# A change to a kernel

A Trainium2 kernel in raw Bass. Each change is traced through the code before it is run; then its result is given, and at the end why.

## The inputs

The reference program's inputs, by name, type and shape:

~~~text
L0_attn_a_x: float32 [4, 1024, 128]
L0_attn_a_W_kv_down: float32 [128, 128]
L0_attn_a_W_k_up: float32 [128, 128]
L0_attn_a_W_v_up: float32 [128, 128]
L0_attn_a_W_q: float32 [128, 128]
L0_attn_a_W_q_rope: float32 [128, 32]
L0_attn_a_W_k_rope: float32 [128, 32]
L0_attn_a_W_o: float32 [128, 128]
L0_attn_b_Wq: float32 [128, 128]
L0_attn_b_Wk: float32 [128, 128]
L0_attn_b_Wv: float32 [128, 128]
L0_ffn_router_w: float32 [8, 128]
L0_ffn_w1: float32 [8, 128, 512]
L0_ffn_b1: float32 [8, 512]
L0_ffn_w2: float32 [8, 512, 128]
L0_ffn_b2: float32 [8, 128]
~~~

## The kernel

This version passes the check below. Parts that the changes do not touch are left out, as marked.

~~~python
from contextlib import ExitStack
import concourse.bass as bass
from concourse import mybir
F32 = mybir.dt.float32
BF16 = mybir.dt.bfloat16
F32R = mybir.dt.float32r
I32, U32 = mybir.dt.int32, mybir.dt.uint32
ALU = mybir.AluOpType
ACT = mybir.ActivationFunctionType
AX = mybir.AxisListType
P = 128
B, T, D = 4, 1024, 128
NC = T // P
HALF = 512
NHALF = T // HALF
CPH = HALF // P
HD = 8
GH = 4
NG = D // HD // GH
STEPS = B * NG
DR = 32
NE, HID = 8, 512
# ... lines 23 to 31 left out
PRIME = 2
# ... lines 33 to 36 left out
def mk_program(nc, x_in, w_kv_down, w_k_up, w_v_up, w_q, w_q_rope, w_k_rope, w_o, wq_b, wk_b, wv_b,
               router_w, w1, b1, w2, b2, cos2, sin2, out):
    ctx = ExitStack()
    with ctx:
# ... lines 41 to 46 left out
        def sem(name, primed=True):
            names[0] += 1
            if primed and spare_sems:
                made = spare_sems.pop()
            else:
                made = ctx.enter_context(nc.semaphore(f"{name}_{names[0]}"))
            (fresh if primed else bare).append(made)
            return made
# ... lines 55 to 68 left out
        ident = sb("ident", [P, P])
# ... lines 70 to 72 left out
        wa = sb("wa", [P, 5, D])
# ... lines 74 to 84 left out
        y_all = v_all
# ... lines 86 to 105 left out
        bank = [pb(f"bank{i}") for i in range(4)]
# ... lines 107 to 112 left out
        def load():
# ... lines 114 to 116 left out
            with nc.Block() as block:
                @block.sync
                def _(e):
# ... lines 120 to 141 left out
                def _(e):
# ... lines 143 to 172 left out
                def _(e):
# ... lines 174 to 180 left out
                def _(e):
# ... lines 182 to 216 left out
        class Norm:
            def __init__(self, buf):
                self.xn_buf = [buf(f"xn{i}", [P, NC, D]) for i in range(2)]
                self.xnT_buf = [buf(f"xnT{i}", [P, T]) for i in range(2)]
                self.stats, self.lnv = buf("stats", [P, B * NC, 6]), buf("lnv", [P, 5, B * NC])
                self.var, self.std = sem("ln_var"), sem("ln_std")
                self.xn, self.tr, self.ev = sem("ln_xn"), sem("ln_tr"), sem("ln_ev")
                self.ch = sem("ln_chain")
# ... lines 225 to 247 left out
            def vector(self, e, b, par):
                e.wait_ge(self.tr, PRIME + (b - 1) * NHALF)
                for c in range(NC):
                    at = bass.ds(b * NC + c, 1)
                    ins = e.tensor_scalar(self.xn_buf[par][:, c, :], x_sb[:, at, :].rearrange("p o d -> p (o d)"),
                                          self.lnv[:, 2, at], self.lnv[:, 0, at], ALU.subtract, ALU.mult)
                    if c % CPH == CPH - 1:
                        ins.then_inc(self.xn, 1)
            def tensor(self, e, b, par):
                for h in range(NHALF):
                    e.wait_ge(self.ev, PRIME + (b - 1) * NHALF + h + 1)
                    e.wait_ge(self.xn, PRIME + b * NHALF + h + 1)
                    for c in range(CPH):
                        ins = e.transpose(bank[h][:, c * P:(c + 1) * P], self.xn_buf[par][:, h * CPH + c, :], ident[:, :])
                    ins.then_inc(self.tr, 1)
# ... lines 263 to 268 left out
        def project(latent, ahead_of):
            buf, give_back = of_phase()
            ln = Norm(buf)
            two = range(2)
# ... lines 273 to 286 left out
            with nc.Block() as block:
                @block.tensor
                def _(e):
# ... lines 290 to 328 left out
                def _(e):
# ... lines 330 to 366 left out
                def _(e):
                    ln.vector_stats(e)
                    ln.vector(e, 0, 0)
                    def body(b, par, ahead):
# ... lines 371 to 383 left out
                        if latent:
                            for h in range(NHALF):
# ... lines 386 to 391 left out
                                e.tensor_tensor(rot[h][:, 0, :], rot[h][:, 1, :], rot[h][:, 2, :], ALU.add).then_inc(s_rr, 1)
# ... lines 393 to 397 left out
                def _(e):
# ... lines 399 to 408 left out
                def _(e):
# ... lines 410 to 433 left out
        class CausalStacks:
            NBUF = 3
            def __init__(self, buf):
                self.q, self.k = [], []
                self.s_one = sem("causal_ones", False)
                self.s_in = [[sem(f"causal_stack{i}{J}", False) for J in range(NHALF)] for i in range(self.NBUF)]
                self.grow(buf)
# ... lines 441 to 467 left out
        def attend_causal(stacks, results):
            scale = float((HD + DR) ** -0.5)
            LEAD, NBUF = 27, stacks.NBUF
            FIRST, SECOND = 8, 16
            NP = FIRST + SECOND
            LAST = STEPS * NP
# ... lines 474 to 480 left out
            s_oev, s_ot, s_y, s_ych = sem("o_ev"), sem("o_turned"), sem("y"), sem("y_chain")
# ... lines 482 to 486 left out
            vst = [buf(f"vst{i}", [P, NC, GH, 32]) for i in range(2)]
            pT = buf("pT", [P, NPB, HALF])
            mx = [buf(f"mx{i}", [P, GH * CPH]) for i in range(2)]
            mx2 = [buf(f"mx2{i}", [P, 2, GH * CPH]) for i in range(2)]
# ... lines 491 to 504 stand in the diff
                s, n = divmod(t, NP)
                return 2 * s + (n >= FIRST)
            def unit(u):
                H = half_of(u // 2)
                kc, j = divmod(u - 2 * begins(H), GH)
                return H // 2, H % 2, kc, j, max(0, (kc - H % 2 * CPH) * P)
            def score_at(w):
                G = half_of(w)
                n = w - begins(G)
                if G % 2 == 0:
                    j, c = divmod(n, 2)
                    return G, j, [(2 * c, 0, (2 * c + 1) * P, True), (2 * c + 1, 0, (2 * c + 2) * P, True)]
                j, c = divmod(n, CPH)
                return G, j, [(c, 0, HALF, False), (c, 1, (c + 1) * P, True)]
            def spare_of(w):
                G, j, sides = score_at(w)
                return next((side * HALF + HALF - P for side, (_, _, width, _) in enumerate(sides) if width < HALF), None)
# ... lines 522 to 534 left out
            with nc.Block() as block:
                @block.tensor
                def _(e):
# ... lines 538 to 542 left out
                    def score(w, side):
                        G, j, sides = score_at(w)
                        c, kh, width, diag = sides[side]
                        at, col = G // 2 % NBUF, side * HALF
# ... lines 547 to 552 left out
                    def turn_max(w):
                        G, col = turns[w]
                        return e.transpose(wide[w % 2][0:2 * GH * CPH, col:col + P], mx2[G % 2][:, :, :].rearrange("p i m -> p (i m)"),
                                           ident[:, :])
                    def weigh(quad, half):
                        for i in range(GH):
# ... lines 559 to 561 left out
                            qs = slice(mid, HALF) if half else slice(q0, mid)
                            ins = e.matmul(bank[2 + J][32 * j:32 * (j + 1), qs], vst[s % 2][:, kc, j, :], pT[:, u % NPB, qs],
                                           start=(kc == 0 and half == 0), stop=(kc == (J + 1) * CPH - 1 and half == 1),
# ... lines 565 to 574 stand in the diff
                                e.wait_ge(s_row[H % 2], (H // 2 + 1) * 16)
                            if u >= 2:
                                e.wait_ge(s_p, PRIME + u - 1)
                            t_score(u)
                        if scores:
                            if w == begins(half_of(w)):
                                e.wait_ge(stacks.s_in[w // NP % NBUF][half_of(w) % 2], stacks.loaded(w // NP))
# ... lines 582 to 596 left out
                        if w == LAST + 2:
                            e.wait_ge(s_m2, PRIME + 2 * STEPS)
                            e.wait_ge(s_sf, LAST - 1)
                            turn_max(LAST).then_inc(s_s, 1)
                        if 0 <= t - 3 < LAST and t % 2:
# ... lines 602 to 604 left out
                            if (t - 3) % NP == 0:
                                e.wait_ge(s_vs, PRIME + (t - 3) // NP + 1)
                            if t - 3 == begins(half_of(t - 3)) and half_of(t - 3) >= 2:
                                e.wait_ge(s_y, PRIME + half_of(t - 3) - 1)
                                if half_of(t - 3) % 2 == 0 and half_of(t - 3) // 2 - 1 in LENT:
# ... lines 610 to 614 left out
                        if t - 3 in ends:
                            H = ends[t - 3]
                            e.wait_ge(s_oev, PRIME + H + 1)
# ... lines 618 to 626 stand in the diff
                        G, col = turns[w]
# ... lines 628 to 634 stand in the diff
                            G, j, ((c, _, left, _), (d, _, right, _)) = score_at(w)
                            e.wait_ge(s_s, w + 1)
# ... lines 637 to 650 left out
                        if t - 4 in ends:
                            H = ends[t - 4]
                            e.wait_ge(s_ot, PRIME + H + 1)
                            if H >= 1:
                                e.wait_ge(s_y, PRIME + H)
                            o = bank[2 + H % 2][:, :].rearrange("p (c j r) -> p c j r", c=CPH, j=GH)
                            e.reciprocal(rsum[:, :, :, :], o[:, :, :, HD:HD + 1]).then_inc(s_ych, 1)
                            e.wait_ge(s_ych, PRIME + H + 1)
                            dst = y_all[:, H // 2 // NG, H // 2 % NG, H % 2 * CPH:(H % 2 + 1) * CPH, :]
                            e.tensor_tensor(dst.rearrange("p c (j d) -> p c j d", j=GH), o[:, :, :, 0:HD],
                                            rsum[:, :, :, :].broadcast_to([P, CPH, GH, HD]), ALU.mult).then_inc(s_y, 1)
                        if t - 2 in step_at:
                            next(steps)
                            if t - 2 in last_of:
                                e.sem_inc(s_lent, 1)
                        if t in step_at:
# ... lines 667 to 673 stand in the diff
                                q0 = unit(u)[4]
                                e.wait_ge(s_st, PRIME + u + 1)
                                if u >= NPB:
                                    e.wait_ge(s_pv, PRIME + (u // GH - 1) * GH)
                                e.activation(pT[:, u % NPB, q0:HALF], bank[u % 2][:, q0:HALF], ACT.Exp, scale=scale).then_inc(s_p, 1)
                        if t - 1 in ends:
# ... lines 680 to 683 left out
                            e.activation(o_sb[:, :], bank[2 + H % 2][:, :], ACT.Copy).then_inc(s_oev, 1)
                        if t - 2 in step_at:
                            next(steps)
                @block.gpsimd
                def _(e):
# ... lines 689 to 695 left out
                        e.memset(v[:, :, :, HD:HD + 1], 1.0).then_inc(s_vz, 1)
                        e.wait_ge(s_vz, PRIME + n + 3)
# ... lines 698 to 709 stand in the diff
                            e.wait_ge(s_p, PRIME + (quad + 1) * GH)
                            tiles = pT[:, quad * GH % NPB:quad * GH % NPB + GH, q0:q0 + P]
# ... lines 712 to 726 left out
                        if t - 4 in ends:
                            H = ends[t - 4]
                            if H % 2 and H // 2 + 2 < STEPS:
                                s = H // 2 + 2
                                e.wait_ge(s_pv, PRIME + 2 * begins(H + 1))
                                e.tensor_copy(vst[s % 2][:, :, :, 0:HD],
                                              v_all[:, s // NG, s % NG, :, :].rearrange("p c (j d) -> p c j d", j=GH)).then_inc(s_vs, 1)
                @block.sync
                def _(e):
# ... lines 736 to 739 left out
                    for s in range(STEPS - NBUF):
                        e.wait_ge(s_st, PRIME + 2 * NP * (s + 1))
                        stacks.load(e, s + NBUF)
                    for i in range(2):
                        e.wait_ge(s_row[i], STEPS * 16)
                    for b in range(2):
                        e.wait_ge(routed.xn, PRIME + 2 * (b + 1))
# ... lines 747 to 751 left out
        class PlainStacks:
            NBUF = 3
            def __init__(self, buf):
                self.q = [buf(f"q_st{i}", [P, 2, T], BF16) for i in range(self.NBUF)]
                self.k = [buf(f"k_st{i}", [P, 2, T], BF16) for i in range(self.NBUF)]
                self.s_one = sem("plain_ones", False)
                self.s_in = [sem(f"plain_stack{i}", False) for i in range(self.NBUF)]
# ... lines 759 to 765 left out
            def head_rows(self, dst, t, s, r):
                rows = qk_dram[t].rearrange("n b (g d j) t -> n (b g) d j t", g=NG, j=GH)
                which, n = [pair[t] for pair in PAIRS], 0
                while n < len(which):
# ... lines 770 to 776 left out
                    part = rows[which[n]:which[n] + (1 if step == 0 else count), s, :, 2 * r:2 * r + 2, :]
                    if step == 0:
                        part = part.broadcast_to([count, HD, 2, T])
# ... lines 780 to 789 left out
        def attend_plain(stacks, results):
            scale = float(HD ** -0.5)
            LEAD, NP, NBUF = 26, 16, stacks.NBUF
# ... lines 793 to 800 left out
            s_oev, s_ot, s_y, s_ych = sem("o_ev"), sem("o_turned"), sem("y"), sem("y_chain")
# ... lines 802 to 812 left out
            join = JoinPlain(0)
            routed = Router(buf, 0, wide[1][:, HALF:2 * HALF], wide[0][:, HALF:2 * HALF], results)
# ... lines 815 to 837 left out
            with nc.Block() as block:
                @block.tensor
                def _(e):
# ... lines 841 to 862 left out
                    steps = in_turn(join.tensor(e), routed.tensor(e))
# ... lines 864 to 914 left out
                def _(e):
                    steps = by_step(in_turn(join.vector(e), routed.vector(e)))
                    for t in range(-LEAD, LAST + 8):
# ... lines 918 to 930 left out
                        if H is not None:
                            e.wait_ge(s_ot, PRIME + H + 1)
                            if H >= 1:
                                e.wait_ge(s_y, PRIME + H)
# ... lines 935 to 938 left out
                            e.tensor_tensor(dst.rearrange("p c (j d) -> p c j d", j=GH), o[:, :, :, 0:HD],
                                            rsum[:, :, :, :].broadcast_to([P, CPH, GH, HD]), ALU.mult).then_inc(s_y, 1)
                        if t == BEGIN:
                            e.wait_ge(s_y, PRIME + 4 * NG)
                        if t >= BEGIN:
                            next(steps, None)
                    drain(steps)
                @block.scalar
                def _(e):
                    steps = in_turn(join.scalar(e), routed.scalar(e))
                    for t in range(-LEAD, LAST + 8):
                        if 0 <= t < LAST:
                            for u in (2 * t, 2 * t + 1):
# ... lines 952 to 954 left out
                                e.activation(pT[:, u % NPB, :], bank[u % 2][:, :], ACT.Exp, scale=scale).then_inc(s_p, 1)
                        H = ends_half(t, 1)
                        if H is not None:
                            e.wait_ge(s_pv, PRIME + (H + 1) * NP * 2)
                            if H >= 1:
                                e.wait_ge(s_ot, PRIME + H)
                            e.activation(o_sb[:, :], bank[2 + H % 2][:, :], ACT.Copy).then_inc(s_oev, 1)
                        G = turns_max(t)
                        if G is not None:
# ... lines 964 to 966 left out
                            e.activation(nmp[G % 2][:, :], bank[2 + G % 2][0:GH * 3 * CPH, 0:P], ACT.Copy).then_inc(s_m, 1)
                        if t >= BEGIN:
                            next(steps, None)
                    drain(steps)
                @block.gpsimd
                def _(e):
# ... lines 973 to 981 left out
                    for t in range(-LEAD, LAST + 8):
                        H = ends_half(t, 3)
                        if H is not None and H % 2 and H // 2 + 2 < STEPS:
                            s = H // 2 + 2
                            e.wait_ge(s_pv, PRIME + (H + 1) * NP * 2)
                            e.tensor_copy(vst[s % 2][:, :, :, 0:HD],
                                          v_all[:, s // NG, s % NG, :, :].rearrange("p c (j d) -> p c j d", j=GH)).then_inc(s_vs, 1)
                        G = turns_max(t)
                        if G is not None:
# ... lines 991 to 993 left out
                            whole, part = mxw[G % 2], mx3[G % 2]
                            e.tensor_copy(part[:, :, 0, :], whole[:, :, :]).then_inc(s_mch, 1)
                            e.wait_ge(s_mch, PRIME + 3 * G + 1)
                            e.tensor_tensor(mxr[:, :, :], whole[:, :, :], part[:, :, 0, :], ALU.subtract).then_inc(s_mch, 1)
                            e.wait_ge(s_mch, PRIME + 3 * G + 2)
                            e.tensor_copy(part[:, :, 1, :], mxr[:, :, :]).then_inc(s_mch, 1)
                            e.wait_ge(s_mch, PRIME + 3 * G + 3)
                            e.tensor_tensor(part[:, :, 2, :], mxr[:, :, :], part[:, :, 1, :], ALU.subtract).then_inc(s_m3, 1)
                @block.sync
                def _(e):
# ... lines 1004 to 1006 left out
                    for t in range(-LEAD, LAST + 8):
                        G = turns_max(t)
                        if G is not None:
                            e.wait_ge(s_m, PRIME + G + 1)
                            s, J = divmod(G, 2)
# ... lines 1012 to 1016 left out
                        if H is not None and H % 2 and H // 2 + NBUF < STEPS:
                            e.wait_ge(s_st, PRIME + (H + 1) * NP * 2)
                            stacks.load(e, H // 2 + NBUF)
                    for i in range(2):
                        e.wait_ge(s_row[i], PRIME + STEPS * 64)
                    for b in range(2):
                        e.wait_ge(routed.xn, PRIME + 2 * (b + 1))
                        e.dma_start(xn_dram[0][b * T:(b + 1) * T, :].rearrange("(c p) d -> p c d", p=P), routed.xn_buf[b][:, :, :]
                                    ).then_inc(s_rows, 16)
                    e.wait_ge(s_rows, PRIME + 32)
# ... lines 1027 to 1081 stand in the diff
                self.h, self.add = h, sem("added")
            def gpsimd(self, e):
                return iter(())
            def tensor(self, e):
                for b in range(2):
                    yield
            def scalar(self, e):
                for b in range(2):
                    yield
            def vector(self, e):
                for b in range(2):
                    for g in range(NG):
                        at = 2 * self.h + b
                        rows = x_sb[:, at * NC:(at + 1) * NC, g * 32:(g + 1) * 32]
                        e.tensor_tensor(rows, rows, y_all[:, at, g, :, :], ALU.add).then_inc(self.add, 1)
                    if b:
                        self.added(e)
                    yield
                    yield
            def added(self, e):
                e.wait_ge(self.add, PRIME + 2 * NG)
# ... lines 1103 to 1106 left out
        def drain(steps):
            for _ in steps:
                pass
        def in_turn(*parts):
            for part in parts:
                yield from part
        class Router:
            STEPS = 30
            def __init__(self, buf, h, side, counts, kept):
                self.h, self.side = h, side
                self.stats, self.lnv = buf(f"stats{h}", [P, 2 * NC, 6]), buf(f"lnv{h}", [P, 5, 2 * NC])
                self.xn_buf = [buf(f"xn{h}{i}", [P, NC, D]) for i in range(2)]
                self.xnT = [buf(f"xnT{h}{i}", [P, HALF]) for i in range(2)]
                self.m = buf(f"row_max{h}", [P, 2 * NC])
                self.prob = buf(f"prob{h}", [P, NC, 2, NE])
                self.byrow = buf(f"byrow{h}", [P, P])
                self.count, self.count2 = buf(f"count{h}", [P, 3], BF16), buf(f"count2{h}", [P, 2], BF16)
                self.found, self.taken = kept["found"] if kept else buf(f"found{h}", [P, 1], I32), buf(f"taken{h}", [P, 1], I32)
                self.trials, self.passes = buf(f"trials{h}", [P, 3], I32), buf(f"passes{h}", [P, 3])
                self.digit, self.tail = buf(f"digit{h}", [P, 1]), buf(f"tail{h}", [P, 8])
                self.mask, self.tie, self.scan = (buf(f"{n}{h}", [P, P]) for n in ("mask", "tie", "scan"))
                self.last_one = kept["last_one"] if kept else buf(f"last_one{h}", [P, P])
                self.gate = kept["gate"] if kept else buf(f"gate{h}", [P, P])
                self.last_tok = kept["last_tok"] if kept else buf(f"last_tok{h}", [R, 1], U32)
                self.both, self.slot, self.gres = buf(f"both{h}", [P, P]), buf(f"slot{h}", [P, P]), buf(f"gres{h}", [P, NC, R])
                self.ch, self.var, self.std = sem("chain"), sem("ln_var"), sem("ln_std")
                self.xn, self.tr, self.ev, self.lg = sem("ln_xn"), sem("ln_tr"), sem("ln_ev"), sem("logits")
                self.sub, self.exp, self.pr, self.t = sem("max_off"), sem("exp"), sem("prob"), sem("prob_turned")
                self.cnt, self.tot, self.g, self.gt = sem("counted"), sem("totalled"), sem("slots_gates"), sem("slots_gates_turned")
                self.last_sum, self.last_at = sem("last_sum"), sem("last_at")
                self.known = sem("gates_known")
                self.logits = counts[:, 0:CPH * NE].rearrange("p (c e) -> p c e", c=CPH)
                self.totals = counts[:, CPH * NE:CPH * NE + 16]
            def xn_of(self, q, c):
                return self.xn_buf[q // 2][:, (q % 2) * CPH + c, :]
            def vector(self, e):
# ... lines 1143 to 1168 left out
                e.tensor_tensor(lnv[:, 3, :], lnv[:, 1, :], lnv[:, 3, :], ALU.add).then_inc(self.var, 1)
# ... lines 1170 to 1227 left out
                e.tensor_tensor_scan(scan, tie, tie, 0.0, ALU.add, ALU.max).then_inc(self.cnt, 1)
# ... lines 1229 to 1242 left out
                e.scalar_tensor_tensor(self.slot[:, :], scan, tail[:, 4:5], mask, ALU.add, ALU.mult).then_inc(self.g, 1)
# ... lines 1244 to 1256 left out
                e.tensor_reduce(tail[:, 5:6], self.both[:, :], AX.X, ALU.add).then_inc(self.last_sum, 1)
# ... lines 1258 to 1262 left out
            def scalar(self, e):
                yield
                e.wait_ge(self.var, PRIME + 1)
                e.activation(self.lnv[:, 4, :], self.lnv[:, 3, :], ACT.Sqrt).then_inc(self.std, 1)
                yield
                for q in range(4):
                    e.wait_ge(self.tr, PRIME + q + 1)
                    e.activation(self.xnT[q % 2][:, :], self.side[:, :], ACT.Copy).then_inc(self.ev, 1)
                    yield
                    yield
                rows = self.prob.rearrange("p c b e -> p (c b e)")
                e.wait_ge(self.sub, PRIME + 1)
                e.activation(rows, rows, ACT.Exp).then_inc(self.exp, 1)
                for i in range(10, self.STEPS):
                    yield
            def tensor(self, e):
                yield
                yield
                for q in range(4):
                    e.wait_ge(self.xn, PRIME + q + 1)
                    for c in range(CPH):
                        ins = e.transpose(self.side[:, c * P:(c + 1) * P], self.xn_of(q, c), ident[:, :])
                    ins.then_inc(self.tr, 1)
                    yield
                    e.wait_ge(self.ev, PRIME + q + 1)
                    for c in range(CPH):
                        ins = e.matmul(self.logits[:, c, :], self.xnT[q % 2][:, c * P:(c + 1) * P], rwt[:, :], start=True, stop=True)
                    ins.then_inc(self.lg, 1)
                    yield
                yield
                e.wait_ge(self.pr, PRIME + 1)
                e.transpose(self.side[:, 0:P], self.prob.rearrange("p c b e -> p (c b e)"), ident[:, :]).then_inc(self.t, 1)
                yield
                for i in range(NDIGIT):
                    e.wait_ge(self.cnt, PRIME + i + 1)
                    e.matmul(self.totals[:, 0:3], same_row[:, :], self.count[:, :], start=True, stop=True).then_inc(self.tot, 1)
                    yield
                e.wait_ge(self.cnt, PRIME + NDIGIT + 1)
                e.matmul(self.totals[:, 4:6], same_row[:, :], self.count2[:, :], start=True, stop=True)
                e.matmul(self.totals[:, 6:8], row_earlier[:, :], self.count2[:, :], start=True, stop=True).then_inc(self.tot, 1)
                yield
                e.wait_ge(self.g, PRIME + 2)
                e.transpose(self.side[:, 0:P], self.slot[:, :], ident[:, :])
                e.transpose(self.side[:, P:2 * P], self.gate[:, :], ident[:, :]).then_inc(self.gt, 1)
                yield
                e.wait_ge(self.last_sum, PRIME + 1)
                e.matmul(self.totals[:, 8:9], same_rowf[:, :], self.tail[:, 5:6], start=True, stop=True).then_inc(self.tot, 1)
                yield
        def ffn(last, first_half):
            buf, give_back = of_phase()
# ... lines 1313 to 1319 stand in the diff
            gsl = [buf(f"gsl{i}", [P, NMH, 1]) for i in range(4)]
            xg = [buf(f"xg{i}", [P, NMH, D]) for i in two]
            yg = [buf(f"yg{i}", [P, NMH, D]) for i in two]
            xgT = [buf(f"xgT{i}", [P, HALF]) for i in two]
            hT = buf("hT", [P, KH, HALF])
            xl, xlT = [buf(f"xl{h}", [R, D]) for h in two], [buf(f"xlT{h}", [P, 2, NE]) for h in two]
            hl, ylT = buf("hl", [P, KH, 2]), [buf(f"ylT{h}", [P, NC, 2, NE]) for h in two]
            yl_blk = [buf(f"yl_blk{h}", [P, 4, D]) for h in two]
            s_base, s_w, s_rows = [sem(f"base_out{h}") for h in two], [sem(f"weights{ex}") for ex in range(NE)], sem("rows_out")
            s_pick, s_pk, s_f, s_fch, s_ix, s_gk = (sem(n) for n in ("picks", "picks_read", "slot_facts", "facts_chain", "indices", "gates"))
            s_g = [sem(f"gathered{i}", False) for i in two]
            s_gl = [sem(f"last_gathered{h}", False) for h in two]
            s_sc = [sem(f"added{b}", False) for b in two]
            s_tr, s_xev, s_h, s_a = sem("turned"), sem("turned_ev"), sem("hidden"), sem("gelu")
            s_y, s_yev, s_yl = sem("expert_out"), sem("gated"), sem("last_out")
            s_lt, s_ltev, s_ylT, s_ylr, s_blk = (sem(n) for n in ("last_turned", "last_ev", "last_kept", "last_by_row", "last_blocks"))
            s_fin, s_add = sem("bias"), sem("bias_added")
            s_back, s_out = [sem(f"back{h}") for h in two], sem("out")
# ... lines 1338 to 1340 left out
            y_ps = bank[2]
# ... lines 1342 to 1352 left out
            with nc.Block() as block:
                @block.sync
                def _(e):
# ... lines 1356 to 1383 left out
                def _(e):
# ... lines 1385 to 1399 left out
                    def scatter(n):
# ... lines 1401 to 1403 left out
                        for b in two:
                            if n >= 1:
                                e.wait_ge(s_sc[b], 32 * n)
                            for m in (2 * b, 2 * b + 1):
                                e.indirect_dma_start(acc_dram[n // NE], bass.IndirectOffsetOnAxis(ap=idx[n % 4][:, m:m + 1], axis=0),
                                                     yg[n % 2][:, m, :], None, compute_op=ALU.add).then_inc(s_sc[b], 16)
                    drain(join.gpsimd(e))
                    e.wait_ge(s_primed, 1 + last)
# ... lines 1412 to 1422 left out
                def _(e):
# ... lines 1424 to 1435 left out
                    def turn_last(h):
                        e.wait_ge(s_gl[h], 16)
                        e.wait_ge(s_xev, PRIME + h * NE)
                        e.transpose(bank[0][:, 0:R], xl[h][:, :], ident[0:R, 0:R]).then_inc(s_lt, 1)
                        e.wait_ge(s_ltev, PRIME + h + 1)
                    def turn_out(h):
                        e.wait_ge(s_ylT, PRIME + h + 1)
                        e.transpose(yl_ps, ylT[h].rearrange("p c b e -> p (c b e)"), ident[:, :]).then_inc(s_ylr, 1)
# ... lines 1444 to 1453 left out
                                 start=False, stop=True, tile_position=(2 * R * r, 0), skip_group_check=True).then_inc(s_fin, 1)
                    e.wait_ge(s_primed, 1 + last)
# ... lines 1456 to 1462 stand in the diff
                        h, ex = divmod(n, NE)
                        if ex == 0:
# ... lines 1465 to 1467 left out
                        for m in range(NMH):
                            ins = e.transpose(bank[0][:, m * P:(m + 1) * P], xg[n % 2][:, m, :], ident[:, :])
# ... lines 1470 to 1478 left out
                        for k in range(KH):
                            tile_free(n * TILES + k)
# ... lines 1481 to 1488 stand in the diff
                            read_slots(NE)
                        if n == NE:
# ... lines 1491 to 1498 left out
                        for m in range(NMH):
                            for k in range(KH):
# ... lines 1501 to 1508 stand in the diff
                        if n == NE:
                            e.wait_ge(s_blk, PRIME + 1)
# ... lines 1511 to 1522 left out
                @block.scalar
                def _(e):
# ... lines 1525 to 1531 stand in the diff
                        if ex == 0:
                            e.wait_ge(s_lt, PRIME + h + 1)
                            e.activation(xlT[h].rearrange("p b e -> p (b e)"), bank[0][:, 0:R], ACT.Copy).then_inc(s_ltev, 1)
# ... lines 1535 to 1537 left out
                        e.activation(xgT[n % 2][:, :], bank[0][:, :], ACT.Copy).then_inc(s_xev, 1)
                        advance(other, n, 0)
                        for k in range(KH):
                            if k == 0:
                                e.wait_ge(s_y, PRIME + n)
# ... lines 1543 to 1545 left out
                        if n == 0:
                            drain(added)
# ... lines 1548 to 1557 left out
                def _(e):
# ... lines 1559 to 1568 left out
                    def index(n):
# ... lines 1570 to 1573 left out
                        e.tensor_tensor(idxf[:, :], fsb[:, :, 0], fsb[:, :, 1], ALU.add).then_inc(s_fch, 1)
                        e.tensor_tensor(gpart[:, :], fsb[:, :, 2], fsb[:, :, 3], ALU.add).then_inc(s_fch, 1)
                        if n >= 4:
                            for b in two:
# ... lines 1578 to 1580 left out
                        e.tensor_tensor(gsl[n % 4][:, :, 0], gpart[:, :], fsb[:, :, 4], ALU.add).then_inc(s_gk, 1)
                    def blocks(h):
                        e.wait_ge(s_yl, PRIME + NE * (h + 1))
                        e.tensor_copy(ylT[h][:, :, :, :], ylT_ps.rearrange("p e (o b) -> p o b e", o=1).broadcast_to([P, NC, 2, NE])
# ... lines 1585 to 1590 left out
                    def add_bias(h, q):
                        e.wait_ge(s_back[h], PRIME + 32)
                        e.wait_ge(s_fin, PRIME + 4 * h + q + 1)
                        rows = x_sb[:, h * 2 * NC:(h + 1) * 2 * NC, :].rearrange("p (b r c) d -> p r c b d", b=2, c=2)[:, q]
                        e.tensor_tensor(rows, fin_bank[h][q].rearrange("p (c b d) -> p c b d", c=2, b=2), rows, ALU.add).then_inc(s_add, 1)
                    other, added = by_step(half[1].vector(e)), by_step(join.vector(e))
                    pick(0)
# ... lines 1598 to 1604 stand in the diff
                    for n in range(UNITS):
                        h, ex = divmod(n, NE)
                        advance(other, n, 0)
# ... lines 1608 to 1611 left out
                        elif n == NE:
                            index(NE + 1)
                            pick(NE + 2)
                            index(NE + 2)
# ... lines 1616 to 1624 stand in the diff
                        if n == 0:
                            drain(added)
                        advance(other, n, 2)
                        advance(other, n, 3)
                        if n == 6:
                            drain(other)
                        e.wait_ge(s_y, PRIME + n + 1)
                        if n >= 2:
                            for b in two:
                                e.wait_ge(s_sc[b], 32 * (n - 1))
                        e.wait_ge(s_gk, PRIME + n + 1)
                        e.tensor_tensor(yg[n % 2][:, :, :], y_ps[:, :].rearrange("p (m d) -> p m d", m=NMH),
                                        gsl[n % 4][:, :, :].broadcast_to([P, NMH, D]), ALU.mult).then_inc(s_yev, 1)
# ... lines 1638 to 1644 left out
        misc, side = wide[1][:, 0:HALF], wide[1][:, HALF:2 * HALF]
        load()
        buf, give_back = of_phase()
        causal_stacks = CausalStacks(buf)
        project(True, causal_stacks)
        routed = attend_causal(causal_stacks, kept)
        give_back()
        ffn(False, routed)
        buf, give_back = of_phase()
        plain_stacks = PlainStacks(buf)
        project(False, plain_stacks)
        routed = attend_plain(plain_stacks, kept)
# ... lines 1657 to 1667 left out
def kernel(**inputs):
# ... lines 1669 to 1675 left out
    for name, a in named:
        arrays[f"in_{name}"] = a
        args.append(nc.dram_tensor(f"in_{name}", a.shape, mybir.dt.from_np(a.dtype), kind="ExternalInput").ap())
    args.append(nc.dram_tensor("out_0", (B, T, D), F32, kind="ExternalOutput").ap())
# ... lines 1680 to 1682 left out
~~~

## The check

Each version is built for the chip and then run in the instruction-level simulator with its race detector on. The run must end, and the outputs must be finite and agree with the reference within bounds. A version can fail by a data race, a semaphore race, a deadlock, NaN or inf, wrong values, a read of memory that it has not written, or a refusal by the build. The simulator fills memory that was never written with NaN and refuses most reads of bytes that still belong to an earlier tile.

## Change 1, to the kernel above

~~~diff
--- before.py
+++ after.py
@@ -491,14 +491,21 @@
             nmp = [buf(f"nmp{i}", [2 * GH * CPH, P], F32R) for i in range(2)]
             o_sb = buf("o_sb", [P, HALF])
             rsum = buf("rsum", [P, CPH, GH, 1])
-            join = JoinProjected(buf, 0, bank[2][:, :], bank[2][:, :], True)
-            routed = Router(buf, 0, bank[2][:, :], bank[2][:, HALF - 2 * CPH * NE:HALF], results)
+            stage = [buf(f"stage{i}", [P, NC, D]) for i in range(2)]
+            stT = [buf(f"stT{i}", [P, HALF]) for i in range(2)]
+            lent = bank[2][:, :]
+            joins = []
+            for b in range(3):
+                joins.append(JoinProjected(b, stage[b % 2], stT, lent, lent, joins[-1] if joins else None))
+            routed = Router(buf, 0, lent, lent[:, HALF - 2 * CPH * NE:HALF], results)
             s_rows, s_lent = sem("rows_out"), sem("bank_lent", False)
-            LENT = {8: (13, 15, 17, 19, 21, 23), 9: (13, 15, 17, 19), 10: (13, 15, 17, 19, 21, 23), 11: (13, 15, 17, 21, 23),
-                    12: (13, 15, 17, 19, 21, 23), 13: (13, 15, 17, 19, 21, 23), 14: (13, 15, 17, 19, 21)}
+            LENT = {8: (13, 15, 17, 19, 21, 23), 9: (13, 15, 17, 19, 21, 23), 10: (13, 15, 17, 19, 21, 23), 11: (13, 15, 19, 21, 23),
+                    12: (13, 15, 17, 19, 21, 23), 13: (13, 15, 17, 19, 21, 23), 14: (13, 15, 19), 15: (13, 15, 17, 19)}
             step_at = [NP * s + at for s, ats in LENT.items() for at in ats]
             last_of = {NP * s + ats[-1] for s, ats in LENT.items()}
-            assert len(step_at) == join.STEPS + routed.STEPS
+            steps_of = lambda part: in_turn(part(joins[0]), part(joins[1]), part(routed), part(joins[2]))
+            staged_at = {8 * NP + 5: 0, 8 * NP + 9: 1, 13 * NP + 5: 2}
+            assert len(step_at) == 3 * JoinProjected.STEPS + routed.STEPS
             def begins(H):
                 return H // 2 * NP + H % 2 * FIRST
             def half_of(t):
@@ -565,10 +572,13 @@
                                            tile_position=(0, 32 * j), skip_group_check=True)
                             if half:
                                 ins.then_inc(s_pv, 1)
-                    steps = in_turn(join.tensor(e), routed.tensor(e))
+                    steps = steps_of(lambda part: part.tensor(e))
                     for t in range(-LEAD, LAST + 10):
                         w, u = t + LEAD, 2 * t
                         tiles, scores = 0 <= t < LAST, w < LAST
+                        if t - 2 in step_at:
+                            e.wait_ge(s_y, PRIME + 2 * ((t - 2) // NP) + 1)
+                            next(steps)
                         if tiles:
                             H = half_of(t)
                             if t == begins(H):
@@ -618,9 +628,6 @@
                             for c in range(CPH):
                                 ins = e.transpose(bank[2 + H % 2][:, c * P:(c + 1) * P], o_sb[:, c * P:(c + 1) * P], ident[:, :])
                             ins.then_inc(s_ot, 1)
-                        if t - 1 in step_at:
-                            e.wait_ge(s_y, PRIME + 2 * ((t - 1) // NP) + 1)
-                            next(steps)
                 @block.vector
                 def _(e):
                     def keep_max(w):
@@ -628,7 +635,7 @@
                         if G >= 2:
                             e.wait_ge(s_row[G % 2], G // 2 * 16)
                         e.tensor_copy(nmp[G % 2][:, :], wide[w % 2][0:2 * GH * CPH, col:col + P]).then_inc(s_m, 1)
-                    steps = in_turn(join.vector(e), routed.vector(e))
+                    steps = steps_of(lambda part: part.vector(e))
                     for t in range(-LEAD, LAST + 10):
                         w = t + LEAD
                         if w < LAST:
@@ -667,7 +674,7 @@
                             next(steps)
                 @block.scalar
                 def _(e):
-                    steps = in_turn(join.scalar(e), routed.scalar(e))
+                    steps = steps_of(lambda part: part.scalar(e))
                     for t in range(-LEAD, LAST + 10):
                         if 0 <= t < LAST:
                             for u in (2 * t, 2 * t + 1):
@@ -698,12 +705,15 @@
                     for s in range(2):
                         e.tensor_copy(vst[s][:, :, :, 0:HD], v_all[:, s // NG, s % NG, :, :].rearrange("p c (j d) -> p c j d", j=GH)
                                       ).then_inc(s_vs, 1)
-                    staging = join.gpsimd(e)
+                    staging = iter(())
                     for t in range(-LEAD, LAST + 10):
-                        if t == 8 * NP + 5:
-                            e.wait_ge(s_y, PRIME + 4 * NG)
-                        if t >= 8 * NP + 5:
-                            next(staging, None)
+                        if t in staged_at:
+                            b = staged_at[t]
+                            e.wait_ge(s_y, PRIME + 2 * NG * (b + 1))
+                            if b >= 2:
+                                e.wait_ge(joins[0].t, PRIME + joins[b - 2].n + 2)
+                            staging = joins[b].gpsimd(e)
+                        next(staging, None)
                         if t % 2 == 0 and 2 <= t <= LAST and at_diagonal(t // 2 - 1):
                             quad = t // 2 - 1
                             q0 = unit(quad * GH)[4]
@@ -1027,55 +1037,52 @@
             give_back()
             return routed
         class JoinProjected:
-            STEPS = 8
-            def __init__(self, buf, h, turned, out, shared):
-                self.h, self.turned, self.out, self.shared = h, turned, out, shared
-                self.stage = buf(f"stage{h}", [P, 2, NC, D])
-                self.stT = [buf(f"stT{h}{i}", [P, HALF]) for i in range(2)]
-                self.g = sem(f"staged{h}", False)
-                self.t, self.ev, self.mm, self.add = sem("turned"), sem("turned_ev"), sem("o_proj"), sem("added")
+            STEPS = 4
+            def __init__(self, b, stage, stT, turned, out, after=None):
+                self.b, self.stage, self.stT, self.turned, self.out = b, stage, stT, turned, out
+                self.n = after.n + 2 if after else 0
+                self.g = after.g if after else sem("staged", False)
+                self.t, self.ev = (after.t, after.ev) if after else (sem("turned"), sem("turned_ev"))
+                self.mm, self.add = (after.mm, after.add) if after else (sem("o_proj"), sem("added"))
             def gpsimd(self, e):
-                for b in range(2):
-                    for g in range(NG):
-                        e.tensor_copy(self.stage[:, b, :, g * 32:(g + 1) * 32], y_all[:, 2 * self.h + b, g, :, :]).then_inc(self.g, 1)
-                        yield
+                for g in range(NG):
+                    e.tensor_copy(self.stage[:, :, g * 32:(g + 1) * 32], y_all[:, self.b, g, :, :]).then_inc(self.g, 1)
+                    yield
             def tensor(self, e):
-                for q in range(4):
-                    b, hh = divmod(q, 2)
-                    e.wait_ge(self.g, NG * (b + 1))
-                    if q >= 1 and self.shared:
-                        e.wait_ge(self.add, PRIME + q)
+                for q in range(2):
+                    if q == 0:
+                        e.wait_ge(self.g, NG * (self.n // 2 + 1))
+                    if self.n + q:
+                        e.wait_ge(self.add, PRIME + self.n + q)
                     for c in range(CPH):
-                        ins = e.transpose(self.turned[:, c * P:(c + 1) * P], self.stage[:, b, hh * CPH + c, :], ident[:, :])
+                        ins = e.transpose(self.turned[:, c * P:(c + 1) * P], self.stage[:, q * CPH + c, :], ident[:, :])
                     ins.then_inc(self.t, 1)
                     yield
-                    e.wait_ge(self.ev, PRIME + q + 1)
-                    if q >= 1:
-                        e.wait_ge(self.add, PRIME + q)
+                    e.wait_ge(self.ev, PRIME + self.n + q + 1)
                     for c in range(CPH):
-                        ins = e.matmul(self.out[:, c * P:(c + 1) * P], self.stT[q % 2][:, c * P:(c + 1) * P], wa[:, 4, :],
+                        ins = e.matmul(self.out[:, c * P:(c + 1) * P], self.stT[q][:, c * P:(c + 1) * P], wa[:, 4, :],
                                        start=True, stop=True)
                     ins.then_inc(self.mm, 1)
                     yield
             def scalar(self, e):
-                for q in range(4):
-                    e.wait_ge(self.t, PRIME + q + 1)
-                    e.activation(self.stT[q % 2][:, :], self.turned[:, :], ACT.Copy).then_inc(self.ev, 1)
+                for q in range(2):
+                    e.wait_ge(self.t, PRIME + self.n + q + 1)
+                    e.activation(self.stT[q][:, :], self.turned[:, :], ACT.Copy).then_inc(self.ev, 1)
                     yield
                     yield
             def vector(self, e):
-                for q in range(4):
-                    yield
-                    yield
-                    yield
-                    e.wait_ge(self.mm, PRIME + q + 1)
-                    at = self.h * 2 * NC + q * CPH
+                for q in range(2):
+                    yield
+                    yield
+                    yield
+                    e.wait_ge(self.mm, PRIME + self.n + q + 1)
+                    at = self.b * NC + q * CPH
                     rows = x_sb[:, at:at + CPH, :]
                     e.tensor_tensor(rows, self.out[:, :].rearrange("p (c d) -> p c d", c=CPH), rows, ALU.add).then_inc(self.add, 1)
-                    e.wait_ge(self.add, PRIME + q + 1)
+                    e.wait_ge(self.add, PRIME + self.n + q + 1)
                     yield
             def added(self, e):
-                e.wait_ge(self.add, PRIME + 4)
+                e.wait_ge(self.add, PRIME + self.n + 2)
         class JoinPlain:
             STEPS = 2
             def __init__(self, h):
@@ -1313,7 +1320,7 @@
             two = range(2)
             w1b, w2b = buf("w1b", [P, NE, HID]), buf("w2b", [P, NE, KH, D])
             half = [first_half, Router(buf, 1, side, bank[1], None)]
-            join = JoinPlain(1) if last else JoinProjected(buf, 1, bank[1], side, False)
+            join = JoinPlain(1) if last else JoinProjected(3, buf("stage", [P, NC, D]), [buf(f"stT{i}", [P, HALF]) for i in two], bank[1], side)
             picks = [[buf(f"picks{i}{b}", [P, NC, 2 * P], BF16) for b in two] for i in two]
             fsb, idxf, gpart = buf("fsb", [P, NMH, NFACT]), buf("idxf", [P, NMH]), buf("gpart", [P, NMH])
             idx = [buf(f"idx{i}", [P, NMH], U32) for i in range(4)]
@@ -1456,7 +1463,7 @@
                     other, added = half[1].tensor(e), join.tensor(e)
                     next(added)
                     read_slots(0)
-                    for _ in range(4):
+                    for _ in range(2):
                         next(added, None)
                     read_slots(1)
                     for n in range(UNITS):
@@ -1481,8 +1488,7 @@
                             e.matmul(tile_bank[(n * TILES + k) % 2], w1b[:, ex, k * P:(k + 1) * P], xgT[n % 2][:, :],
                                      start=True, stop=True).then_inc(s_h, 1)
                         if n == 0:
-                            for _ in range(2):
-                                next(added, None)
+                            drain(added)
                             read_slots(2)
                         advance(other, n, 1)
                         if n == NE - 1:
@@ -1501,8 +1507,6 @@
                                 ins = e.matmul(y_ps[:, m * P:(m + 1) * P], hT[:, k, m * P:(m + 1) * P],
                                                w2b[:, ex, k, :], start=(k == 0), stop=(k == KH - 1))
                             if m == 1:
-                                if n == 0:
-                                    drain(added)
                                 advance(other, n, 2)
                         ins.then_inc(s_y, 1)
                         e.wait_ge(s_a, PRIME + n * TILES + KH + 1)
@@ -1525,7 +1529,7 @@
                     e.wait_ge(s_primed, 1 + last)
                     other = half[1].scalar(e)
                     added = join.scalar(e)
-                    for _ in range(5):
+                    for _ in range(3):
                         next(added, None)
                     for n in range(UNITS):
                         h, ex = divmod(n, NE)
@@ -1598,7 +1602,7 @@
                     next(added)
                     index(0)
                     pick(1)
-                    for _ in range(6):
+                    for _ in range(3):
                         next(added, None)
                     index(1)
                     pick(2)
@@ -1616,9 +1620,6 @@
                             pick(NE + 3)
                         elif n + 2 < UNITS and not NE <= n + 2 <= NE + 1:
                             index(n + 2)
-                        if n == 0:
-                            for _ in range(2):
-                                next(added, None)
                         advance(other, n, 1)
                         if n + 3 < UNITS and not NE <= n + 3 <= NE + 3:
                             pick(n + 3)
~~~

### Trace

1. Hunks in order.
- attend_causal setup: two `stage` [P, NC, D], two `stT`, three `JoinProjected` (batches 0, 1, 2) on bank[2], a new `LENT`, `steps_of`, `staged_at`.
- Tensor: the lent step moves from the end of an iteration (`t - 1`) to the start of the next (`t - 2`).
- Vector and scalar: only the generator changes.
- GpSimd: three stagings, at t = 197, 201 and 317.
- `JoinProjected`: one batch each, two halves, counts offset by `n`, semaphores shared through `after`.
- ffn: join of batch 3 only, turned = bank[1], out = side. Tensor takes 1+2 steps then drains in unit 0, scalar takes 3, vector takes 1+3.

2. Counts. NG = 4, NP = 24, STEPS = 16, LAST = 384. The lists in `LENT` hold 6+6+6+5+6+6+3+4 = 42, and the assert wants 3*4+30 = 42, so it holds. The join yields 4 times on tensor, 4 on scalar and 8 on vector. Vector takes two `next` per slot, at `t` and at `t - 2`. `Router.tensor` yields 2+8+1+1+NDIGIT+3, which is 30 for NDIGIT = 15; `Router.scalar` yields 2+8+20 = 30.

3. Does moving the tensor step change its order? The old place was the last statement of iteration at+1, and the new one is ahead of any instruction of iteration at+2. The issue order is the same, and `(t - 2) // NP` gives the same step. For slot 205, t = 207 waits `PRIME + 17`, which is H = 16's y. The vector engine writes that at t-4 = 200, so t = 204.

4. First join by hand. T0 at slot 13 writes bank[2] after g >= 4. Scalar in iteration 15 waits t >= PRIME+1 and fills stT[0]. M0 at slot 15 waits ev PRIME+1 and overwrites bank[2]. The vector's fourth `next` (t = 17) waits mm PRIME+1, adds and increments add. T1 waits add PRIME+1, so it cannot overwrite M0's result unread. M1 needs no wait of its own on add, because T1's wait precedes it on the same queue.

5. Join 1 has n = 2. T waits g >= 8, then add >= PRIME+2 and PRIME+3. stT[0] is rewritten by scalar only after t >= PRIME+3, an increment that follows M0 of join 0 on TensorE; the Trainium skill's TensorE page says matmuls complete in program order. Join 2 has n = 4: g >= 12, add >= PRIME+4, mm >= PRIME+5. Apart from the priming by PRIME, each of the join's semaphores has a single incrementing engine.

6. Could staging read y too early, or overwrite a live stage? b = 0 at t = 197 waits s_y PRIME+8 (steps 0 to 3) and makes its four copies at t = 197 to 200. b = 1 at t = 201 waits PRIME+16, whose last y is issued at t = 196. The first generator has issued all four copies before it is replaced. b = 2 at t = 317 waits PRIME+24, plus `joins[0].t` >= PRIME+2, so both transposes that read stage[0] are complete. Tensor passed those in step 8, so there is no cycle.

7. Groups against loans. Indices 0-5 go to step 8, 6-11 to step 9, 12-17 to step 10, 18-22 to step 11, 23-28 to step 12, 29-34 to step 13, 35-37 to step 14 and 38-41 to step 15. Router steps now break after r3, r9, r14, r20 and r26; formerly after r1, r7, r12, r18 and r24. Is anything in bank[2] live over a break? r3 and r9 are logits steps like r7. r14, r20 and r26 are digit totals like r12, r18 and r24. The vector's reads are left out, but these breaks fall on the same kinds of step as before, and `s_lent` is incremented after the vector's `t - 2` call. r9 and r26 are the last trips of their kinds, so some doubt remains there.

8. Step 15 in `LENT`: its slots are t = 373 to 379, used by tensor at 375 to 381. The wait is s_y PRIME+31, for H = 30, done at t = 372. H = 31 uses bank[3]. No later even half waits for the eighth `s_lent`. The lines that form the loan count are left out; keys 8 to 14 keep their order. Vector's last call is at t = 381, below 394.

9. Does a new step create a deadlock? T1 waits for an add issued in the vector iteration of the previous slot, at least two earlier. M waits for scalar's ev from the previous slot's iteration. Vector in iteration slot+2 waits for a tensor step at the start of that same iteration, which asks only for vector work from earlier iterations. With slots 13, 15, 19 the two vector calls still alternate. No cycle appears.

10. One point on generators: anything in `Router.vector` after its last yield now runs at the first call of join 2, and any surplus yield would shift join 2. Those lines are left out. The old exact count of 38 slots also fitted tensor and scalar exactly, which makes 60 vector yields likely, though it is not printed.

11. ffn. Tensor: T0, `read_slots(0)`, M0, T1 (new wait add PRIME+1), `read_slots(1)`, unit 0 tiles, M1, `read_slots(2)`. Vector (taking `by_step` as stopping at the first yield of each pair, its body being left out): step 1 is empty, then `index(0)`, `pick(1)`, step 2 is empty, step 3 adds q0, step 4 is empty, then `index(1)`, `pick(2)`; q1 is added, after its wait mm PRIME+2, by `drain(added)` in unit 0. Can vector's wait on M1 in unit 0 lock? M1 stands after unit 0's tiles, which need index 0 and slots already read; `read_slots(1)` needs `pick(1)`, already issued. The former code had M2 at this same point of tensor, and its q2 add even ahead of `index(1)`. Add q0 comes after M0, which needs only scalar's first step, so T1's wait is met.

12. Scalar takes 3 steps, copying T0 and T1 before unit 0, so ev reaches PRIME+2 before M1 needs it. M1 writes side only after T1's wait on add PRIME+1. M1 is the join's last write of side, and it now comes before `advance(other, n, 1)`, earlier than the old last matmul.

13. Which rows does each consumer see? attend's router covers batches 0 and 1, both added by joins 0 and 1 before r0. ffn's `half[1]` covers batches 2 and 3: batch 2 was added in the previous block, and batch 3 is added by vector before `half[1]`'s first vector step. `added` waits PRIME+n+2 = PRIME+2 for join 3, which equals its two increments.

14. Space and names. In attention, 2*4 KiB of stage replaces 8 KiB and stT is unchanged; ffn shrinks by 4 KiB. Semaphores stay at five per chain. Operands are legal: GpSimd touches only SBUF, and matmul output is 512 fp32, one bank. `y_all[:, self.b, g, :, :]` and the stage slice are both [P, NC, 32].

15. Weighing: no fault follows from the printed lines. The riskiest new access is the restaging of stage[0] for batch 2, closed by `e.wait_ge(joins[0].t, PRIME + joins[b - 2].n + 2)`. Next is join 2 on bank[2] in step 15, closed by the s_y wait in the tensor loop. Remaining doubt sits in the unseen router vector yields and its reads at the moved breaks. The forecast is a pass.

Verdict before the run: it passes the check (chance of passing: 83 in 100).

### Result

The version passed the check. It also gave the right result on a Trainium2 chip.

## Why change 1 passed

A near version failed with a data race:

~~~text
PsumBankConflict: PSUM bank conflict (core 0): PE WRITE(bank2) and the earlier DVE READ(bank2) both use PSUM bank 2, partitions 0-31, and nothing orders them: the earlier instruction is DVE instruction #520 and engine PE is only synchronized with DVE instructions through #517.
Prior Instruction I-7229 : DVE TensorTensor wait:S[o_proj_60]>=4 out=[dt.float32@x_sb_set+512:[[4096, 128], [1, 512]]] in=[dt.float32@bank2_set:[[512, 128], [1, 512]], dt.float32@x_sb_set+512:[[4096, 128], [1, 512]]] op=AluOpType.add  update:S[added_61]++1
[cut]
~~~

From that version to this one:

~~~diff
--- before.py
+++ after.py
@@ -1053,5 +1053,5 @@
                     if q == 0:
                         e.wait_ge(self.g, NG * (self.n // 2 + 1))
-                    else:
+                    if self.n + q:
                         e.wait_ge(self.add, PRIME + self.n + q)
                     for c in range(CPH):
~~~

The weak spot is the handover of `bank[2]` between joins. In `attend_causal` each `JoinProjected` gets `lent` as both `turned` and `out`, so join 1's first transposes overwrite the bank that VectorE reads in join 0's second add. TensorE now meets `if self.n + q:` and `e.wait_ge(self.add, PRIME + self.n + q)`. For join 1 that is n = 2, q = 0, so `added` >= 4, which is join 0's second add.

The near version had `else:` there, so at q = 0 it waited only on `self.g`, counted by GpSimd. The step's `s_y` wait of `PRIME + 17` was already met for slot 13 of step 8 and orders nothing later.

Its message names a DVE TensorTensor waiting `o_proj_60` >= 4, reading `bank2` and incrementing `added_61`. With PRIME = 2, `PRIME + self.n + q + 1` = 4 gives n + q = 1: join 0's second add. The printed part of the message does not show the PE instruction. The next TensorE write of `bank[2]` after that add is join 1's first group of transposes, in slot 21 of step 8, and the one line that differs is the wait ahead of it.

The deciding rule is in the message, and the Trainium skill's PSUM page agrees: two engines must not touch one bank and quadrant together. Join 2 likewise waits for `added` >= 6, and `s_y` >= `PRIME + 31` places it behind the router's earlier VectorE work.

The trace in hindsight. The forecast was right. Step 5 decided it: it gives join 1's first wait as `add >= PRIME+2`, the very wait the near version lacked. Step 15 ranked the restaging of `stage[0]` as the riskiest access and did not name this handover.

The 42 slots, the router breaks r3, r9, r14, r20, r26, and the s_y targets all recount.

Steps 7, 8, 10 and 11 leaned on left-out lines: the router's vector reads, the count behind `s_lent`, the router's vector yields and the body of `by_step`. The simulator pass shows these doubts cause no failure the check sees, and the chip gave the right result.

To carry over. When one job on a shared PSUM bank is split into chained jobs with running counts, check that each job's first TensorE write waits for the previous job's last VectorE read, not only for its own input.
